# A change to a kernel

A Trainium2 kernel in raw Bass. Each change is traced through the code before it is run; then its result is given, and at the end why.

## The inputs

From the reference program:

~~~python
kernel_name = 'mk_xattn_seq_d2_seqx_r8_3ed397'
~~~

The reference program's inputs, by name, type and shape:

~~~text
x: float32 [8, 256, 160]
ctx_768: float32 [8, 1601, 96]
L0_xattn_w_q: float32 [160, 160]
L0_xattn_w_k: float32 [160, 96]
L0_xattn_w_v: float32 [160, 96]
L0_xattn_w_k_dis: float32 [160, 96]
L0_xattn_w_v_dis: float32 [160, 96]
L0_xattn_w_gate: float32 [1, 96]
L0_xattn_b_gate: float32 [1]
L0_xattn_anat_gate_logit: float32 []
L0_xattn_dis_gate_logit: float32 []
L0_xattn_w_out: float32 [160, 160]
L0_xattn_b_out: float32 [160]
L1_xattn_Wq: float32 [160, 160]
L1_xattn_Wk: float32 [96, 160]
L1_xattn_Wv: float32 [96, 160]
L1_xattn_Wq_ca: float32 [4, 160]
L1_xattn_Wk_ca: float32 [96, 160]
L1_xattn_Wv_ca: float32 [96, 160]
L1_xattn_Wout: float32 [160, 160]
L1_xattn_b_out: float32 [160]
~~~

## The kernel

This version passes the check below. Parts that the changes do not touch are left out, as marked.

~~~python
import numpy as np
import concourse.bass as bass
from concourse import mybir
from contextlib import ExitStack
B, S, D, C, NKEY, NCA = 8, 256, 160, 96, 1597, 4
NCTX = NKEY + NCA
P = 128
QT = S // P
H0, D0, T0 = 20, 8, 16
HA = P // D0
HB = H0 - HA
H1, D1 = 8, 20
G, HG = 2, 4
PAD = 32
KT = -(-NKEY // P)
LAST = NKEY - (KT - 1) * P
CH = 400
# ... lines 18 to 23 stand in the diff
NP = 4
PARTS_K = (0, 0, 0, 1, 1, 2)
PARTS_Q = (0, 1, 2, 0, 1, 0)
TERMS = len(PARTS_K)
KR = TERMS * D1
# ... lines 29 to 35 stand in the diff
def offsets(table):
    at, out = 0, {}
    for name, n in table.items():
        out[name] = (at, at + n)
        at += n
# ... lines 41 to 60 stand in the diff
    @property
    def n(self):
        return 2 * self.i + self.c
    @property
    def half(self):
        return self.i + self.c // 2
def wait(eng, sem, value):
    if not (isinstance(value, int) and value <= 0):
        eng.wait_ge(sem, value)
def steps(eng, step):
# ... lines 71 to 74 left out
    with eng.Fori(0, 2) as i:
        for c in (1, 2):
            step(Batch(i, c + 2), Batch(i, c + 1), Batch(i, c), Batch(i, c - 1))
    step(one(7), one(6), one(5), one(4))
# ... lines 79 to 85 stand in the diff
    SC1 = float(D1) ** -0.5
    ctx = ExitStack()
    with ctx:
        def sb(name, shape, dt=fp32):
            return ctx.enter_context(nc.sbuf_tensor(name, shape, dt))
        def sem(name):
            return ctx.enter_context(nc.semaphore(name))
        wp = sb("wp", [P, N128])
        wc = sb("wc", [C, N96])
        def W(name, rows=P):
            return wp[0:rows, O128[name][0]:O128[name][1]]
        def Wc(name, rows=C):
            return wc[0:rows, O96[name][0]:O96[name][1]]
        cT = [sb(f"cT{p}", [C, NCTX]) for p in range(2)]
        can = [sb(f"can{p}", [NCA, C]) for p in range(2)]
        sev = sb("sev", [C, 1])
# ... lines 102 to 111 left out
        e0 = sb("e0", [P, QT, 2 * H0 * T0])
# ... lines 113 to 115 left out
        z0a = sb("z0a", [P, S])
        z0b = sb("z0b", [HB * D0, S])
        hT = [sb(f"hT{p}", [P, G, S]) for p in range(2)]
        hn = [sb(f"hn{p}", [P, QT, G * P]) for p in range(2)]
        res = [sb(f"res{p}", [P, QT, D]) for p in range(2)]
# ... lines 121 to 127 stand in the diff
        qa = [sb(f"qa{p}", [KR + 3, H1, S], bf16) for p in range(2)]
        mx = sb("mx", [P, H1 * QT, NCH])
# ... lines 130 to 133 left out
        pr = sb("pr", [P, NP, HALF * S])
        k2b = sb("k2b", [P, G, HG, NCA])
# ... lines 136 to 145 stand in the diff
        m2 = sb("m2", [NC2, H1])
        d2 = sb("d2", [NC2, H1])
        p2e = sb("p2e", [H1 * NCA, S])
        zc = [sb(f"zc{p}", [P, G, S]) for p in range(2)]
        us = sb("us", [P, G, S])
        rb = sb("rb", [P, G, S])
        o1 = rb[:, :, :].rearrange("p g s -> p (g s)")[:, 0:QT * D]
        bank = [ctx.enter_context(nc.psum_tensor(f"bank{n}", [P, 512], fp32)) for n in range(8)]
        U, SX, M0, M1 = bank[3], bank[4:6], bank[6], bank[7]
        kscr = nc.dram_tensor("kscr", (2, 3, D, KW), bf16).ap()
        qscr = nc.dram_tensor("qscr", (2, 3, D, S), bf16).ap()
        mscr = nc.dram_tensor("mscr", (G, 3, HG * QT, P), bf16).ap()
        w_loaded = sem("w_loaded")
        in_loaded = [sem(f"in_loaded{p}") for p in range(2)]
        ones_loaded = sem("ones_loaded")
        consts = sem("consts")
        m0_full, m0_read = sem("m0_full"), sem("m0_read")
        m1_full, m1_read = sem("m1_full"), sem("m1_read")
        fin_full, fin_read = sem("fin_full"), sem("fin_read")
        sev_ready = sem("sev_ready")
        gz_ready, gz_exp = sem("gz_ready"), sem("gz_exp")
# ... lines 167 to 176 stand in the diff
        kq_loaded = [[sem(f"kq_loaded{p}{g}") for g in range(G)] for p in range(2)]
        sx_full, sx_read = sem("sx_full"), sem("sx_read")
        msp_ready = sem("msp_ready")
        mscr_done = sem("mscr_done")
        m_loaded = [sem(f"m_loaded{g}") for g in range(G)]
        st_full, exp_done, pv_done = sem("st_full"), sem("exp_done"), sem("pv_done")
        caqb_ready, cm_ready = sem("caqb_ready"), sem("cm_ready")
        cden_ready, pc_ready = sem("cden_ready"), sem("pc_ready")
        s2_exp, p2_ready = sem("s2_exp"), sem("p2_ready")
        res_ready = sem("res_ready")
        u_read, z1_ready = sem("u_read"), sem("z1_ready")
        out_stored = sem("out_stored")
        passed = sem("passed")
        prep_no = lambda b, name: NPREP * b.n + PREP.index(name) + 1
# ... lines 191 to 197 stand in the diff
            return bank[(k + b.par) % ST]
        def last_use(b, k):
# ... lines 200 to 202 left out
        def on_its_own(eng):
            eng.sem_inc(passed, 1)
# ... lines 205 to 263 stand in the diff
        def _(pe):
            def mm(o, lhs, rhs, start=True, stop=True):
                return nc.tensor.matmul(o, lhs, rhs, start=start, stop=stop)
# ... lines 267 to 271 left out
            def prep_piece(b, name):
                p, at = b.par, PREP.index(name)
                wait(pe, m0_read, NPREP * b.n + at)
# ... lines 275 to 281 stand in the diff
                        t = cT[p][:, tok[s]]
                        mm(M0[:, s * T0:(s + 1) * T0], wk[s][:, 0:P], t)
# ... lines 284 to 317 left out
                            last = nc.tensor.transpose(M0[:, o:o + P], e0[:, t, c * P:(c + 1) * P], W("ident"))
# ... lines 319 to 324 left out
                elif name == "h":
                    for g in range(G):
                        o = M0[:, g * S:(g + 1) * S]
                        mm(o, W("wo0a")[:, g * P:(g + 1) * P], z0a[:, :], True, False)
# ... lines 329 to 337 stand in the diff
                        for g in range(G):
                            last = mm(M0[0:SPLIT_A, u * S:(u + 1) * S], w[:, g, u * SPLIT_A:(u + 1) * SPLIT_A],
                                      hT[p][:, g, :], g == 0, g == G - 1)
                last.then_inc(m0_full, 1)
            def rate_piece(b, name):
# ... lines 343 to 355 left out
                elif name == "caq":
                    for g in range(G):
                        last = mm(M1[:, g * NC2:(g + 1) * NC2], Wc("wqca", NCA)[:, g * P:(g + 1) * P],
                                  can[p][:, :])
# ... lines 360 to 381 stand in the diff
                        for a in range(G):
                            last = mm(M1[:, g * NC2:(g + 1) * NC2], w[:, a, g, :], c1T[:, a, :],
# ... lines 384 to 399 left out
                    last = nc.tensor.transpose(M1[0:n, 0:P], nm[:, g * n:(g + 1) * n], W("ident"))
# ... lines 401 to 422 left out
            def values(b, k):
                p = b.par
                g, t, u = unit(k)
                if k % (UNITS // G) == 0:
                    if g == 0:
                        pe.wait_ge(m1_read, rate_no(b, "v4"))
                    wait(pe, u_read, G * b.n + g)
                pe.wait_ge(exp_done, UNITS * b.n + k + 1)
                rows = P if t < KT - 1 else LAST
                if rows < P:
                    on_its_own(pe)
                for j in range(HALF):
                    q = HALF * u + j
                    last = mm(U[PAD * q:PAD * (q + 1), g * S:(g + 1) * S], v[p][0:rows, t, g * HG + q, :],
                              pr[0:rows, k % NP, j * S:(j + 1) * S], t == 0, t == KT - 1)
                last.then_inc(pv_done, 1)
# ... lines 439 to 442 left out
            def project(b):
# ... lines 444 to 449 left out
                last.then_inc(fin_full, 1)
            def step(prep, rate, att, fin):
# ... lines 452 to 482 stand in the diff
            def f(o, i, func=ACT.Copy, **kw):
                return nc.scalar.activation(o, i, func, **kw)
            def prep_piece(b, name):
# ... lines 486 to 497 left out
                elif name in ("t0", "t1", "t2"):
# ... lines 499 to 501 left out
                    f(pT0[:, 2 * n:2 * n + w, :].rearrange("p a s -> p (a s)"), M0[:, 0:w * S]).then_inc(m0_read, 1)
                elif name == "z":
# ... lines 504 to 509 stand in the diff
                    f(qs, M0[0:SPLIT_A, :], scale=SC1).then_inc(m0_read, 1)
            def rate_piece(b, name):
                p = b.par
                if name[0] == "v":
# ... lines 514 to 518 left out
                    f(v[p][0:rows, t0:t1, :, 0:D1],
                      M1[0:rows, 0:(t1 - t0) * D].rearrange("p (t h d) -> p t h d", h=H1, d=D1))\
                        .then_inc(m1_read, 1)
                elif name == "caq":
                    act.wait_ge(m1_full, rate_no(b, name))
                    wait(act, caqb_ready, b.n)
# ... lines 525 to 540 stand in the diff
                elif name == "c2":
                    act.wait_ge(m1_full, rate_no(b, name))
                    f(c2T[:, :, :].rearrange("p g c -> p (g c)"), M1[:, 0:G * NC2], scale=SC1).then_inc(m1_read, 1)
# ... lines 544 to 546 left out
                elif name == "zc":
                    act.wait_ge(m1_full, rate_no(b, name))
                    wait(act, z1_ready, G * (b.n - 1))
                    f(zc[p][:, :, :].rearrange("p g s -> p (g s)"), M1[:, :]).then_inc(m1_read, 1)
            def copy_u(b, g):
                act.wait_ge(pv_done, UNITS * b.n + (g + 1) * (UNITS // G))
# ... lines 553 to 584 stand in the diff
        def _(dve):
            dve.wait_ge(w_loaded, 32)
            mult, add, sub = ALU.mult, ALU.add, ALU.subtract
            def tt(o, a, b, op):
                return nc.vector.tensor_tensor(o, a, b, op)
            def prep_piece(b, name):
# ... lines 591 to 612 left out
                elif name[0] == "k":
                    full()
                    n = int(name[-1])
# ... lines 616 to 622 stand in the diff
                elif name in ("s0", "s1", "s2"):
                    full()
                    wait(dve, qsp_ready, b.n)
# ... lines 626 to 640 left out
                elif name == "h":
                    full()
                    for g in range(G):
                        last = nc.vector.scalar_tensor_tensor(out=hT[p][:, g, :], in0=M0[:, g * S:(g + 1) * S],
# ... lines 645 to 655 stand in the diff
                base = RATE_LINKS * b.n
                if name == "ca":
                    full()
                    for g in range(G):
                        tt(k2b[:, g], M1[:, g * NCA:(g + 1) * NCA].unsqueeze(1).broadcast_to([P, HG, NCA]),
                           W("mask_h").unsqueeze(2).broadcast_to([P, HG, NCA]), mult)
                    tt(v2b[:, :], M1[0:H1 * NCA, S:2 * S], W("mask_v2", H1 * NCA), mult).then_inc(m1_read, 1)
# ... lines 663 to 669 stand in the diff
                    s = M1[0:NC2, 0:H1 * NCA].rearrange("p (h t) -> p h t", h=H1)
                    nc.vector.reduce_max(m2[:, :], s, AX.X).then_inc(rate_chain, 1)
                    dve.wait_ge(rate_chain, base + 4)
                    tt(p2[:, :, :], s, m2[:, :].unsqueeze(2).broadcast_to([NC2, H1, NCA]), sub).then_inc(m1_read, 1)
                elif name in ("m0", "m1"):
                    g = int(name[1])
                    full()
                    wait(dve, mscr_done, 16 * (G * b.n + g))
                    at = base + (1, 7)[g]
                    m = M1[0:HG * QT, 0:P]
                    nc.vector.tensor_copy(msp[:, 0, :], m).then_inc(rate_chain, 1)
                    dve.wait_ge(rate_chain, at + 1)
                    tt(mr[:, :], m, msp[:, 0, :], sub).then_inc(m1_read, 1)
                    dve.wait_ge(m1_read, rate_no(b, name))
                    nc.vector.tensor_copy(msp[:, 1, :], mr[:, :]).then_inc(rate_chain, 1)
                    dve.wait_ge(rate_chain, at + 2)
                    tt(msp[:, 2, :], mr[:, :], msp[:, 1, :], sub).then_inc(msp_ready, 1)
            def group_max(b, g):
                n = HG * QT
                dve.wait_ge(sx_read, NMAX * b.n + (g + 1) * n * NCH)
# ... lines 690 to 712 stand in the diff
                        dve.wait_ge(prep_chain, PREP_LINKS * prep.n + 8)
                        nc.vector.reciprocal(d0[:, :, :], d0[:, :, :]).then_inc(prep_chain, 1)
                        dve.wait_ge(prep_chain, PREP_LINKS * prep.n + 9)
                        for s in range(2):
# ... lines 717 to 732 stand in the diff
                        nc.vector.reduce_sum(d2[:, :], p2[:, :, :], AX.X).then_inc(rate_chain, 1)
                        dve.wait_ge(rate_chain, base + 1)
                        nc.vector.reciprocal(d2[:, :], d2[:, :]).then_inc(rate_chain, 1)
# ... lines 736 to 751 stand in the diff
            def tt(o, a, b, op):
                return nc.gpsimd.tensor_tensor(o, a, b, op)
            nc.gpsimd.memset(kspa[0:3, 0, :], 1.0).then_inc(consts, 1)
# ... lines 755 to 758 left out
            def split(b, name):
# ... lines 760 to 763 left out
                else:
                    rows, parts = P, [kspb[:, a, n, :] for a in range(3)]
# ... lines 766 to 786 stand in the diff
                on_its_own(pool)
# ... lines 788 to 792 left out
            def normalise(b, g):
                pool.wait_ge(fin_read, 3 * b.n + g + 1)
                tt(us[:, g, :], us[:, g, :], rb[:, g, :], ALU.mult).then_inc(z_chain, 1)
# ... lines 796 to 831 stand in the diff
                            last = tt(res[rate.par][:, t, :].rearrange("p (h d) -> p h d", d=D1),
# ... lines 833 to 851 stand in the diff
            steps(pool, step)
def kernel(x, ctx_768, L0_xattn_w_q, L0_xattn_w_k, L0_xattn_w_v, L0_xattn_w_k_dis, L0_xattn_w_v_dis,
# ... lines 854 to 858 left out
    def cols(a):
        a = np.asarray(a)
        out = np.zeros((*a.shape[:-1], G, HG, PAD), a.dtype)
        out[..., :D1] = a.reshape(*a.shape[:-1], G, HG, D1)
        return out.reshape(*a.shape[:-1], G * P)
# ... lines 864 to 874 left out
    wo0 = cols(np.asarray(L0_xattn_w_out).T)
# ... lines 876 to 882 stand in the diff
        mask_h=same(r // PAD, np.arange(HG)), mask_v=same(r // T0, np.arange(64) // D0),
        mask_v4=same(r % 64 // T0, np.arange(32) // D0),
        logits=np.stack([np.broadcast_to(np.asarray(a).reshape(()), (P,)) for a in (
            L0_xattn_b_gate, L0_xattn_anat_gate_logit, L0_xattn_dis_gate_logit)], 1),
        wq0=rows(np.asarray(L0_xattn_w_q).T), wo0a=wo0[:P], wo0b=wo0[P:],
        wq1=np.concatenate([wq1, np.zeros((P, G, 2 * SPLIT_A - D), np.float32)], 2),
        wqpp=cols(wq1), wo1=rows(L1_xattn_Wout),
        mask_v2=same(np.arange(H1 * NCA) // NCA, np.arange(G * P) // PAD))
    w128 = table(P, W128, O128, items)
# ... lines 892 to 898 left out
    w96 = table(C, W96, O96, items)
    xp = cols(x)
# ... lines 901 to 907 stand in the diff
    nc = bacc.Bacc("TRN2", target_bir_lowering=False, num_devices=1)
# ... lines 909 to 913 left out
~~~

## The check

Each version is built for the chip and then run in the instruction-level simulator with its race detector on. The run must end, and the outputs must be finite and agree with the reference within bounds. A version can fail by a data race, a semaphore race, a deadlock, NaN or inf, wrong values, a read of memory that it has not written, or a refusal by the build. The simulator fills memory that was never written with NaN and refuses most reads of bytes that still belong to an earlier tile.

## Change 1, to the kernel above

~~~diff
--- before.py
+++ after.py
@@ -18,6 +18,7 @@
 NCH = 4
 KW = CH * NCH
 NC2 = 96
+CT = H1 * NC2 // P
 HALF = 2
 UNITS = G * KT * (HG // HALF)
 ST = 3
@@ -29,7 +30,7 @@
 SPLIT_A = 6 * D1
 SPLIT_B = D - SPLIT_A
 W128 = dict(ident=128, spread=128, mask_a=HA, mask_b=HB, mask_h=HG, mask_v=64, mask_v4=32, b0p=G,
-            b0n=G * P, b1n=D, logits=3, wq0=G * D, wo0a=G * P, wo0b=G * P, wq1=G * 2 * SPLIT_A,
+            b1n=D, logits=3, wq0=G * D, wo0a=G * P, wo0b=G * P, wq1=G * 2 * SPLIT_A,
             wqpp=G * G * P, wo1=G * D, mask_v2=G * P)
 W96 = dict(wk0=D, wkd0=D, wv0=D, wvd0=D, wg=1, repeat=S, wk1=SPLIT_A + 64, wv1=D, wkca=G * P,
            wvca=G * P, wqca=G * P)
@@ -41,20 +42,22 @@
     return out, at
 O128, N128 = offsets(W128)
 O96, N96 = offsets(W96)
-PREP = ["small", "k0", "q0", "k1", "s0", "k2", "s1", "k3", "s2", "kb0", "kb1", "t0", "t1", "t2",
-        "z", "h", "hn", "q1"]
-PREP_SLOT = {2 * n: name for n, name in enumerate(PREP)}
-RATE_SLOT = {1: "v0", 3: "v1", 5: "v2", 7: "v3", 9: "v4", 11: "ca", 13: "caq", 15: "cs0",
-             17: "cs1", 19: "cs2", 21: "cs3", 27: "m0", 31: "ct0", 33: "ct1", 35: "ct2", 37: "ct3",
-             39: "c1", 41: "c2", 43: "sc", 47: "pe", 49: "zc", 52: "m1"}
+PREP_SLOT = {0: "small", 2: "q0", 4: "s0", 6: "s1", 8: "s2", 10: "k0", 12: "k1", 14: "k2",
+             16: "t0", 18: "t1", 20: "t2", 22: "z", 25: "h", 28: "q1", 30: "k3", 32: "kb0",
+             34: "kb1", 37: "hn"}
+PREP = [PREP_SLOT[n] for n in sorted(PREP_SLOT)]
+RATE_SLOT = {2: "ca", 4: "caq", 8: "v0", 10: "cs0", 12: "cs1", 16: "cs2", 18: "v1", 20: "v2",
+             24: "ct0", 26: "ct1", 28: "m0", 30: "ct2", 32: "c1", 34: "v3", 36: "c2", 40: "v4",
+             42: "sc", 46: "pe", 48: "zc", 51: "m1"}
 RATE = [RATE_SLOT[n] for n in sorted(RATE_SLOT)]
+DEN1, OUT, DEN0 = 6, 14, 38
+MAX_SLOTS = 47
 NRATE, NPREP = len(RATE), len(PREP)
 KEYS = ["k0", "k1", "k2", "k3", "kb0", "kb1"]
 NMAX = H1 * QT * NCH
 PREP_LINKS = 9
 RATE_LINKS = 9
 KSTORES = 7
-KQ_LINKS = 9
 class Batch:
     def __init__(self, i, c):
         self.i, self.c, self.par = i, c, c % 2
@@ -79,7 +82,7 @@
     step(None, one(7), one(6), one(5))
     step(None, None, one(7), one(6))
     step(None, None, None, one(7))
-def program(nc, x_t, x_n, ctx_t, ca_n, w128, w96, out):
+def program(nc, x_t, ctx_t, ca_n, w128, w96, out):
     fp32, bf16 = mybir.dt.float32, mybir.dt.bfloat16
     ALU, ACT, AX = mybir.AluOpType, mybir.ActivationFunctionType, mybir.AxisListType
     SC0 = 1.0 / float(np.sqrt(D0))
@@ -121,7 +124,7 @@
         qs = e0[0:SPLIT_A, 0, 0:2 * S]
         qsp = sb("qsp", [SPLIT_A, 3, 2 * S], bf16)
         kr = sb("kr", [P, 2, CH])
-        qr = kr[0:SPLIT_A, :, :].rearrange("p a n -> p (a n)")[:, 0:2 * S]
+        qr = sb("qr", [SPLIT_A, 2 * S])
         kspa = sb("kspa", [SPLIT_A, 3, KW], bf16)
         kspb = sb("kspb", [P, 3, 2, CH], bf16)
         ka = [sb(f"ka{p}", [KR + 3, H1, KW], bf16) for p in range(2)]
@@ -136,10 +139,10 @@
         v2b = sb("v2b", [H1 * NCA, G * P])
         caq = sb("caq", [P, G, NC2])
         caqb = sb("caqb", [P, G, HG, NC2])
-        cm = sb("cm", [NC2, H1])
-        cden = sb("cden", [NC2, H1])
-        pc = sb("pc", [NC2, H1, S])
-        pcT = sb("pcT", [P, H1, QT, NC2])
+        cm = sb("cm", [P, CT])
+        cden = sb("cden", [P, CT])
+        pc = sb("pc", [P, CT, S])
+        pcT = sb("pcT", [P, QT, CT * P])
         c1T = sb("c1T", [P, G, NC2])
         c2T = sb("c2T", [P, G, NC2])
         p2 = sb("p2", [NC2, H1, NCA])
@@ -167,10 +170,10 @@
         prep_chain = sem("prep_chain")
         rate_chain = sem("rate_chain")
         split_chain = sem("split_chain")
+        query_chain = sem("query_chain")
         z_chain = sem("z_chain")
         e0_exp, w0_ready, p0_ready = sem("e0_exp"), sem("w0_ready"), sem("p0_ready")
         tok0_ready, tok2_ready = sem("tok0_ready"), sem("tok2_ready")
-        xb_ready = sem("xb_ready")
         k1_ready = sem("k1_ready")
         ksp_ready, qsp_ready = sem("ksp_ready"), sem("qsp_ready")
         kscr_done, qscr_done = sem("kscr_done"), sem("qscr_done")
@@ -191,7 +194,7 @@
         rate_no = lambda b, name: NRATE * b.n + RATE.index(name) + 1
         def chunks_of(k):
             return [(n // (QT * NCH), n // NCH % QT, n % NCH, n)
-                    for n in range(k * NMAX // UNITS, (k + 1) * NMAX // UNITS)]
+                    for n in range(NMAX) if n * MAX_SLOTS // NMAX == k]
         def unit(k):
             return k // (KT * 2), k // 2 % KT, k % 2
         def st_bank(b, k):
@@ -205,59 +208,68 @@
         block = ctx.enter_context(nc.Block())
         @block.sync
         def _(sp):
+            def load_inputs(b):
+                p = b.par
+                sp.dma_start(cT[p][:, :], ctx_t[bass.ds(b.n, 1)].rearrange("a c n -> (a c) n"))\
+                  .then_inc(in_loaded[p], 16)
+                sp.dma_start(hT[p][:, :, :], x_t[bass.ds(b.n, 1)].rearrange("a p g s -> (a p) g s"))\
+                  .then_inc(in_loaded[p], 16)
+                sp.dma_start(can[p][:, :], ca_n[bass.ds(b.n, 1)].rearrange("a t c -> (a t) c"))\
+                  .then_inc(in_loaded[p], 16)
+            load_inputs(Batch(0, 0))
             sp.dma_start(wc[:, :], w96).then_inc(w_loaded, 16)
             sp.dma_start(wp[:, :], w128).then_inc(w_loaded, 16)
             sp.wait_ge(consts, 1)
             for p in range(2):
                 sp.dma_start(ka[p][KR:KR + 3, :, :], kspa[0:3, 0:1, :].broadcast_to([3, H1, KW]))\
                   .then_inc(ones_loaded, 16)
-            def load_parts(b, g):
-                sp.wait_ge(kscr_done, 16 * KSTORES * (b.n + 1))
-                on_its_own(sp)
-                sp.wait_ge(qscr_done, 16 * 2 * (b.n + 1))
-                on_its_own(sp)
+            def load_parts(b, g, stack, scr, parts):
                 wait(sp, st_full, UNITS * (b.n - 2) + (g + 1) * (UNITS // G))
                 on_its_own(sp)
                 for t in range(TERMS):
-                    for stack, scr, parts in ((ka, kscr, PARTS_K), (qa, qscr, PARTS_Q)):
-                        src = scr[b.par, parts[t]].rearrange("(g h d) n -> g d h n", g=G, h=HG)[g]
-                        sp.dma_start(stack[b.par][t * D1:(t + 1) * D1, g * HG:(g + 1) * HG, :], src)\
-                          .then_inc(kq_loaded[b.par][g], 16)
+                    src = scr[b.par, parts[t]].rearrange("(g h d) n -> g d h n", g=G, h=HG)[g]
+                    sp.dma_start(stack[b.par][t * D1:(t + 1) * D1, g * HG:(g + 1) * HG, :], src)\
+                      .then_inc(kq_loaded[b.par][g], 16)
             def step(prep, rate, att, fin):
-                if prep:
-                    p = prep.par
-                    wait(sp, m1_full, NRATE * (prep.n - 2) + RATE.index("c1") + 1)
-                    on_its_own(sp)
-                    wait(sp, res_ready, prep.n - 1)
-                    on_its_own(sp)
-                    sp.dma_start(cT[p][:, :], ctx_t[bass.ds(prep.n, 1)].rearrange("a c n -> (a c) n")).then_inc(in_loaded[p], 16)
-                    sp.dma_start(hT[p][:, :, :], x_t[bass.ds(prep.n, 1)].rearrange("a p g s -> (a p) g s")).then_inc(in_loaded[p], 16)
-                    sp.dma_start(hn[p][:, :, :], x_n[bass.ds(prep.n, 1)].rearrange("a p q d -> (a p) q d")).then_inc(in_loaded[p], 16)
-                    sp.dma_start(can[p][:, :], ca_n[bass.ds(prep.n, 1)].rearrange("a t c -> (a t) c")).then_inc(in_loaded[p], 16)
                 if rate:
-                    load_parts(rate, 1)
+                    load_parts(rate, 1, qa, qscr, PARTS_Q)
+                    load_parts(rate, 1, ka, kscr, PARTS_K)
                 if fin:
                     sp.wait_ge(fin_read, 3 * (fin.n + 1))
                     on_its_own(sp)
-                    sp.dma_start(out[bass.ds(fin.n, 1)].rearrange("a (t q) d -> q (a t) d", q=P), o1.rearrange("p (t d) -> p t d", t=QT))\
-                      .then_inc(out_stored, 16)
+                    sp.dma_start(out[bass.ds(fin.n, 1)].rearrange("a (t q) d -> q (a t) d", q=P),
+                                 o1.rearrange("p (t d) -> p t d", t=QT)).then_inc(out_stored, 16)
                 if prep:
                     wait(sp, kq_loaded[prep.par][1], 16 * 2 * TERMS * prep.half)
                     on_its_own(sp)
-                    sp.wait_ge(ksp_ready, 6 * (prep.n + 1))
-                    on_its_own(sp)
-                    dst = kscr[prep.par].rearrange("a r n -> r a n")
-                    sp.dma_start(dst[0:SPLIT_A], kspa[:, :, :]).then_inc(kscr_done, 16)
-                    for u in range(2):
-                        for a in range(3):
-                            sp.dma_start(kscr[prep.par, a, SPLIT_A:D].rearrange("r (c u n) -> u r c n", c=2, u=2)[u],
-                                         kspb[64 * u:64 * u + SPLIT_B, a, :, :]).then_inc(kscr_done, 16)
                     sp.wait_ge(qsp_ready, prep.n + 1)
                     on_its_own(sp)
                     dst = qscr[prep.par].rearrange("a r n -> r a n")
                     sp.dma_start(dst[0:SPLIT_A], qsp[:, :, 0:S]).then_inc(qscr_done, 16)
                     sp.dma_start(dst[SPLIT_A:D], qsp[0:SPLIT_B, :, S:2 * S]).then_inc(qscr_done, 16)
-                    load_parts(prep, 0)
+                    sp.wait_ge(qscr_done, 32 * (prep.n + 1))
+                    on_its_own(sp)
+                    load_parts(prep, 0, qa, qscr, PARTS_Q)
+                    sp.wait_ge(ksp_ready, len(KEYS) * prep.n + NCH)
+                    on_its_own(sp)
+                    sp.dma_start(kscr[prep.par].rearrange("a r n -> r a n")[0:SPLIT_A], kspa[:, :, :])\
+                      .then_inc(kscr_done, 16)
+                    sp.wait_ge(ksp_ready, len(KEYS) * (prep.n + 1))
+                    on_its_own(sp)
+                    for u in range(2):
+                        for a in range(3):
+                            dst = kscr[prep.par, a, SPLIT_A:D].rearrange("r (c u n) -> u r c n", c=2, u=2)[u]
+                            sp.dma_start(dst, kspb[64 * u:64 * u + SPLIT_B, a, :, :]).then_inc(kscr_done, 16)
+                    sp.wait_ge(kscr_done, 16 * KSTORES * (prep.n + 1))
+                    on_its_own(sp)
+                    load_parts(prep, 0, ka, kscr, PARTS_K)
+                    if not (isinstance(prep.n, int) and prep.n in (0, B - 1)):
+                        sp.wait_ge(m1_full, rate_no(rate, "v4"))
+                        on_its_own(sp)
+                        sp.wait_ge(res_ready, rate.n + 1)
+                        on_its_own(sp)
+                        load_inputs(Batch(prep.i, prep.c + 1))
+            load_inputs(Batch(0, 1))
             steps(sp, step)
             sp.wait_ge(out_stored, 16 * B)
         @block.tensor
@@ -275,7 +287,7 @@
                 wk = [Wc("wk0"), Wc("wkd0")]
                 wv = [Wc("wv0"), Wc("wvd0")]
                 if name == "small":
-                    pe.wait_ge(in_loaded[p], 64 * (b.half + 1))
+                    pe.wait_ge(in_loaded[p], 48 * (b.half + 1))
                     pe.wait_ge(tok0_ready, b.n + 1)
                     for s in range(2):
                         r8 = tok0[:, s, :, :].rearrange("p h k -> p (h k)")
@@ -329,9 +341,9 @@
                         last = mm(o, W("wo0b", 32)[:, g * P:(g + 1) * P], z0b[:, :], False, True)
                 elif name == "hn":
                     for t in range(QT):
-                        o = M0[:, t * G * P:(t + 1) * G * P]
-                        mm(o, z0a[:, t * P:(t + 1) * P], W("wo0a"), True, False)
-                        last = mm(o, z0b[:, t * P:(t + 1) * P], W("wo0b", 32), False, True)
+                        for g in range(G):
+                            last = nc.tensor.transpose(M0[:, (t * G + g) * P:(t * G + g + 1) * P],
+                                                       hT[p][:, g, t * P:(t + 1) * P], W("ident"))
                 elif name == "q1":
                     w = W("wq1").rearrange("p (g d) -> p g d", g=G)
                     for u in range(2):
@@ -360,22 +372,24 @@
                 elif name[:2] == "cs":
                     pe.wait_ge(caqb_ready, b.n + 1)
                     for u in range(2):
-                        h = 2 * int(name[2]) + u
-                        last = mm(M1[0:NC2, u * S:(u + 1) * S], caqb[:, h // HG, h % HG, :],
-                                  hT[p][:, h // HG, :])
+                        g, m = divmod(2 * int(name[2]) + u, CT // G)
+                        last = mm(M1[:, u * S:(u + 1) * S],
+                                  caqb[:, g].rearrange("p h c -> p (h c)")[:, m * P:(m + 1) * P],
+                                  hT[p][:, g, :])
                 elif name[:2] == "ct":
                     pe.wait_ge(pc_ready, b.n + 1)
                     for n in range(4):
-                        h, t = 2 * int(name[2]) + n // 2, n % 2
-                        last = nc.tensor.transpose(M1[:, n * NC2:(n + 1) * NC2], pc[:, h, t * P:(t + 1) * P],
-                                                   W("ident", NC2)[:, 0:NC2])
+                        m, t = 2 * int(name[2]) + n // 2, n % 2
+                        last = nc.tensor.transpose(M1[:, n * P:(n + 1) * P], pc[:, m, t * P:(t + 1) * P],
+                                                   W("ident"))
                 elif name == "c1":
                     for g in range(G):
                         for t in range(QT):
                             for j in range(HG):
                                 last = mm(M1[PAD * j:PAD * (j + 1), g * NC2:(g + 1) * NC2],
                                           hn[p][:, t, g * P + PAD * j:g * P + PAD * (j + 1)],
-                                          pcT[:, g * HG + j, t, :], t == 0, t == QT - 1)
+                                          pcT[:, t, (g * HG + j) * NC2:(g * HG + j + 1) * NC2],
+                                          t == 0, t == QT - 1)
                 elif name == "c2":
                     w = W("wqpp").rearrange("p (a g d) -> p a g d", a=G, g=G)
                     for g in range(G):
@@ -452,31 +466,31 @@
                 for k in range(UNITS):
                     if att:
                         scores(att, k)
-                        if k:
-                            values(att, k - 1)
+                        if k % 2 and k > 2:
+                            values(att, k - 3)
+                            values(att, k - 2)
                     if rate:
                         max_scores(rate, k)
                     if prep and k in PREP_SLOT:
                         prep_piece(prep, PREP_SLOT[k])
                     if rate and k in RATE_SLOT:
-                        if k in (5, 9) and fin:
-                            pe.wait_ge(fin_read, 3 * fin.n + (2 if k == 5 else 3))
-                        if k == 31 and att:
+                        if fin and k > DEN1:
+                            pe.wait_ge(fin_read, 3 * fin.n + (2 if k < OUT else 3))
+                        if att and k > DEN0:
                             pe.wait_ge(fin_read, 3 * att.n + 1)
                         rate_piece(rate, RATE_SLOT[k])
-                    if k == 3 and fin:
-                        pe.wait_ge(m1_read, rate_no(rate, "v1") if rate else NRATE * B)
+                    if fin and k in (DEN1, OUT) or att and k == DEN0:
+                        before = RATE[sum(n < k for n in RATE_SLOT) - 1]
+                        pe.wait_ge(m1_read, rate_no(rate, before) if rate else NRATE * B)
+                    if fin and k == DEN1:
                         denominators(fin, 1)
-                    if k == 7 and fin:
-                        pe.wait_ge(m1_read, rate_no(rate, "v3") if rate else NRATE * B)
+                    if fin and k == OUT:
                         project(fin)
-                    if k == 29 and att:
-                        pe.wait_ge(m1_read, rate_no(rate, "m0") if rate else NRATE * B)
+                    if att and k == DEN0:
                         denominators(att, 0)
                 if att:
+                    values(att, UNITS - 2)
                     values(att, UNITS - 1)
-                if rate:
-                    rate_piece(rate, "m1")
             steps(pe, step)
         @block.scalar
         def _(act):
@@ -504,6 +518,9 @@
                     act.wait_ge(m0_full, prep_no(b, name))
                     f(z0a[:, :], M0[:, 0:S])
                     f(z0b[:, :], M0[0:32, S:2 * S]).then_inc(m0_read, 1)
+                elif name == "hn":
+                    act.wait_ge(m0_full, prep_no(b, name))
+                    f(hn[b.par][:, :, :].rearrange("p t d -> p (t d)"), M0[:, :]).then_inc(m0_read, 1)
                 elif name == "q1":
                     act.wait_ge(m0_full, prep_no(b, name))
                     wait(act, qsp_ready, b.n)
@@ -525,16 +542,17 @@
                     f(caq[:, :, :].rearrange("p g c -> p (g c)"), M1[:, 0:G * NC2], scale=SC1).then_inc(m1_read, 1)
                 elif name[:2] == "cs":
                     n = int(name[2])
-                    act.wait_ge(cm_ready, 4 * b.n + n + 1)
+                    act.wait_ge(cm_ready, CT // 2 * b.n + n + 1)
                     for u in range(2):
                         h = 2 * n + u
-                        last = f(pc[:, h, :], M1[0:NC2, u * S:(u + 1) * S], ACT.Exp, bias=cm[:, h:h + 1],
+                        last = f(pc[:, h, :], M1[:, u * S:(u + 1) * S], ACT.Exp, bias=cm[:, h:h + 1],
                                  accum_out=cden[:, h:h + 1])
                     last.then_inc(m1_read, 1)
                 elif name[:2] == "ct":
                     act.wait_ge(m1_full, rate_no(b, name))
                     n = int(name[2])
-                    f(pcT[:, 2 * n:2 * n + 2, :, :].rearrange("p h t c -> p (h t c)"), M1[:, 0:4 * NC2]).then_inc(m1_read, 1)
+                    f(pcT[:, :, 2 * n * P:(2 * n + 2) * P].rearrange("p t (u c) -> p u t c", u=2),
+                      M1[:, :].rearrange("p (u t c) -> p u t c", u=2, t=QT)).then_inc(m1_read, 1)
                 elif name == "c1":
                     act.wait_ge(m1_full, rate_no(b, name))
                     f(c1T[:, :, :].rearrange("p g c -> p (g c)"), M1[:, 0:G * NC2]).then_inc(m1_read, 1)
@@ -553,32 +571,32 @@
                 wait(act, fin_full, 3 * b.n)
                 f(us[:, g, :], U[:, g * S:(g + 1) * S]).then_inc(u_read, 1)
             def step(prep, rate, att, fin):
-                for k in range(UNITS + 1):
-                    if k == 0 and fin:
-                        copy_u(fin, 1)
-                    if att and k < UNITS:
-                        act.wait_ge(st_full, UNITS * att.n + k + 1)
-                        wait(act, pv_done, UNITS * att.n + k - NP + 1)
-                        g, t, u = unit(k)
-                        rows = P if t < KT - 1 else LAST
-                        f(pr[0:rows, k % NP, :], st_bank(att, k)[0:rows, :], ACT.Exp).then_inc(exp_done, 1)
+                if fin:
+                    copy_u(fin, 1)
+                for n in range(UNITS + 1):
+                    k = n - 1
                     if prep and k in PREP_SLOT:
                         prep_piece(prep, PREP_SLOT[k])
-                    if prep and k == 3:
+                    if prep and k == 1:
                         act.wait_ge(gz_ready, prep.n + 1)
                         f(gate[:, :], gz[:, :], ACT.Exp).then_inc(gz_exp, 1)
-                    if prep and PREP_SLOT.get(k) == "s2":
+                    if prep and k == 9:
                         act.wait_ge(m0_read, prep_no(prep, "s2"))
-                        f(e0[:, :, :].rearrange("p t n -> p (t n)"), e0[:, :, :].rearrange("p t n -> p (t n)"),
-                          ACT.Exp).then_inc(e0_exp, 1)
+                        e = e0[:, :, :].rearrange("p t n -> p (t n)")
+                        f(e, e, ACT.Exp).then_inc(e0_exp, 1)
                     if rate and k in RATE_SLOT:
                         rate_piece(rate, RATE_SLOT[k])
-                    if rate and k == 44:
+                    if rate and k == 43:
                         act.wait_ge(m1_read, rate_no(rate, "sc"))
-                        f(p2[:, :, :].rearrange("p h t -> p (h t)"), p2[:, :, :].rearrange("p h t -> p (h t)"),
-                          ACT.Exp).then_inc(s2_exp, 1)
-                    if k == 27 and att:
+                        e = p2[:, :, :].rearrange("p h t -> p (h t)")
+                        f(e, e, ACT.Exp).then_inc(s2_exp, 1)
+                    if att and k == 27:
                         copy_u(att, 0)
+                    if att and n < UNITS:
+                        act.wait_ge(st_full, UNITS * att.n + n + 1)
+                        wait(act, pv_done, UNITS * att.n + n - NP + 1)
+                        rows = P if unit(n)[1] < KT - 1 else LAST
+                        f(pr[0:rows, n % NP, :], st_bank(att, n)[0:rows, :], ACT.Exp).then_inc(exp_done, 1)
             act.wait_ge(ones_loaded, 32)
             steps(act, step)
         @block.vector
@@ -616,7 +634,6 @@
                     at = KEYS.index(name)
                     dve.wait_ge(k1_ready, len(KEYS) * b.n + at + 1)
                     wait(dve, ksp_ready, len(KEYS) * b.n + at - 1)
-                    wait(dve, qsp_ready, b.n)
                     first = kspa[:, 0, n * CH:(n + 1) * CH] if len(name) == 2 else kspb[:, 0, n, :]
                     rows = SPLIT_A if len(name) == 2 else P
                     tt(kr[0:rows, at % 2, :], M0[0:rows, 0:CH], first, sub).then_inc(m0_read, 1)
@@ -645,11 +662,6 @@
                                                               scalar=W("b0p")[:, g:g + 1], in1=hT[p][:, g, :],
                                                               op0=add, op1=add)
                     last.then_inc(m0_read, 1)
-                elif name == "hn":
-                    full()
-                    dve.wait_ge(xb_ready, b.n + 1)
-                    tt(hn[p][:, :, :].rearrange("p t d -> p (t d)"), M0[:, :],
-                       hn[p][:, :, :].rearrange("p t d -> p (t d)"), add).then_inc(m0_read, 1)
             def rate_piece(b, name):
                 p = b.par
                 full = lambda: dve.wait_ge(m1_full, rate_no(b, name))
@@ -663,7 +675,7 @@
                 elif name[:2] == "cs":
                     full()
                     n = int(name[2])
-                    nc.vector.tensor_reduce(cm[:, 2 * n:2 * n + 2], M1[0:NC2, :].rearrange("p (h s) -> p h s", h=2),
+                    nc.vector.tensor_reduce(cm[:, 2 * n:2 * n + 2], M1[:, :].rearrange("p (h s) -> p h s", h=2),
                                             AX.X, ALU.max, negate=True).then_inc(cm_ready, 1)
                 elif name == "sc":
                     full()
@@ -690,23 +702,19 @@
                 nc.vector.tensor_reduce(nm[:, g * n:(g + 1) * n], mx[:, g * n:(g + 1) * n, :], AX.X, ALU.max,
                                         negate=True).then_inc(rate_chain, 1)
             def step(prep, rate, att, fin):
-                for k in range(UNITS + 1):
-                    if prep and k == 0:
-                        dve.wait_ge(in_loaded[prep.par], 64 * (prep.half + 1))
-                        nc.vector.reduce_sum(sev[:, :], cT[prep.par][:, 0:T0], AX.X).then_inc(sev_ready, 1)
-                    if rate and k < UNITS:
-                        for h, t, c, n in chunks_of(k):
-                            dve.wait_ge(sx_full, NMAX * rate.n + n + 1)
-                            w = min(CH, NKEY - c * CH)
-                            nc.vector.reduce_max(mx[:, h * QT + t, c:c + 1], SX[n % 2][:, 0:w], AX.X).then_inc(sx_read, 1)
+                if prep:
+                    dve.wait_ge(in_loaded[prep.par], 48 * (prep.half + 1))
+                    nc.vector.reduce_sum(sev[:, :], cT[prep.par][:, 0:T0], AX.X).then_inc(sev_ready, 1)
+                for slot in range(UNITS + 1):
+                    k = slot - 1
                     if prep and k in PREP_SLOT:
                         prep_piece(prep, PREP_SLOT[k])
-                    if prep and k == 4:
+                    if prep and k == 2:
                         dve.wait_ge(gz_exp, prep.n + 1)
                         nc.vector.tensor_scalar_add(gate[:, :], gate[:, :], 1.0).then_inc(prep_chain, 1)
                         dve.wait_ge(prep_chain, PREP_LINKS * prep.n + 3)
                         nc.vector.reciprocal(gate[:, :], gate[:, :]).then_inc(prep_chain, 1)
-                    if prep and k == 20:
+                    if prep and k == 10:
                         dve.wait_ge(e0_exp, prep.n + 1)
                         nc.vector.reduce_sum(d0[:, :, :], e0[:, :, :].rearrange("p t (g k) -> p t g k", k=T0), AX.X)\
                             .then_inc(prep_chain, 1)
@@ -717,16 +725,16 @@
                             for o, n in ((s * HA, HA), (2 * HA + s * HB, HB)):
                                 nc.vector.tensor_scalar(d0[:, :, o:o + n], d0[:, :, o:o + n],
                                                         gate[:, s:s + 1], None, mult).then_inc(w0_ready, 1)
-                    if rate and k == 26:
+                    if rate and k == 24:
                         group_max(rate, 0)
-                    if rate and k == UNITS:
+                    if rate and k == 48:
                         group_max(rate, 1)
                     if rate and k in RATE_SLOT:
                         rate_piece(rate, RATE_SLOT[k])
-                    if rate and k == 22:
-                        dve.wait_ge(m1_read, rate_no(rate, "cs3"))
+                    if rate and k == 18:
+                        dve.wait_ge(m1_read, rate_no(rate, "cs2"))
                         nc.vector.reciprocal(cm[:, :], cden[:, :]).then_inc(cden_ready, 1)
-                    if rate and k == 45:
+                    if rate and k == 44:
                         base = RATE_LINKS * rate.n + 4
                         dve.wait_ge(s2_exp, rate.n + 1)
                         dve.wait_ge(m1_read, rate_no(rate, "sc"))
@@ -736,16 +744,22 @@
                         dve.wait_ge(rate_chain, base + 2)
                         tt(p2[:, :, :], p2[:, :, :], d2[:, :].unsqueeze(2).broadcast_to([NC2, H1, NCA]), mult)\
                             .then_inc(p2_ready, 1)
-                    for b, g, at in ((fin, 1, 3), (att, 0, 29)):
+                    for b, g, at in ((fin, 1, DEN1), (att, 0, DEN0)):
                         if b and k == at:
                             dve.wait_ge(fin_full, 3 * b.n + g + 1)
                             wait(dve, out_stored, 16 * b.n)
                             nc.vector.reciprocal(rb[:, g, :], M1[:, 0:S]).then_inc(fin_read, 1)
-                    if fin and k == 7:
+                    if fin and k == OUT:
                         dve.wait_ge(fin_full, 3 * fin.n + 3)
                         dve.wait_ge(res_ready, fin.n + 1)
                         tt(o1, M1[:, 0:QT * D],
                            res[fin.par][:, :, :].rearrange("p t d -> p (t d)"), add).then_inc(fin_read, 1)
+                    if rate:
+                        for h, t, c, n in chunks_of(slot):
+                            dve.wait_ge(sx_full, NMAX * rate.n + n + 1)
+                            w = min(CH, NKEY - c * CH)
+                            nc.vector.reduce_max(mx[:, h * QT + t, c:c + 1], SX[n % 2][:, 0:w], AX.X)\
+                                .then_inc(sx_read, 1)
             steps(dve, step)
         @block.gpsimd
         def _(pool):
@@ -766,21 +780,21 @@
                 pool.wait_ge(m0_read, prep_no(b, name))
                 on_its_own(pool)
                 nc.gpsimd.tensor_copy(parts[1], kr[0:rows, at % 2, :]).then_inc(split_chain, 1)
-                pool.wait_ge(split_chain, KQ_LINKS * b.n + at + 1)
+                pool.wait_ge(split_chain, len(KEYS) * b.n + at + 1)
                 tt(parts[2], kr[0:rows, at % 2, :], parts[1], ALU.subtract).then_inc(ksp_ready, 1)
             def split_queries(b):
-                at = KQ_LINKS * b.n + len(KEYS)
+                at = 3 * b.n
                 pool.wait_ge(m0_read, prep_no(b, "q1"))
                 wait(pool, qscr_done, 32 * b.n)
                 on_its_own(pool)
-                nc.gpsimd.tensor_copy(qsp[:, 0, :], qs).then_inc(split_chain, 1)
-                pool.wait_ge(split_chain, at + 1)
-                tt(qr, qs, qsp[:, 0, :], ALU.subtract).then_inc(split_chain, 1)
-                pool.wait_ge(split_chain, at + 2)
+                nc.gpsimd.tensor_copy(qsp[:, 0, :], qs).then_inc(query_chain, 1)
+                pool.wait_ge(query_chain, at + 1)
+                tt(qr[:, :], qs, qsp[:, 0, :], ALU.subtract).then_inc(query_chain, 1)
+                pool.wait_ge(query_chain, at + 2)
                 on_its_own(pool)
-                nc.gpsimd.tensor_copy(qsp[:, 1, :], qr).then_inc(split_chain, 1)
-                pool.wait_ge(split_chain, at + 3)
-                tt(qsp[:, 2, :], qr, qsp[:, 1, :], ALU.subtract).then_inc(qsp_ready, 1)
+                nc.gpsimd.tensor_copy(qsp[:, 1, :], qr[:, :]).then_inc(query_chain, 1)
+                pool.wait_ge(query_chain, at + 3)
+                tt(qsp[:, 2, :], qr[:, :], qsp[:, 1, :], ALU.subtract).then_inc(qsp_ready, 1)
             def load_maxima(b, g):
                 pool.wait_ge(msp_ready, G * b.n + g + 1)
                 wait(pool, m_loaded[g], 16 * b.n)
@@ -796,36 +810,33 @@
                 pool.wait_ge(z_chain, G * b.n + g + 1)
                 tt(us[:, g, :], us[:, g, :], zc[b.par][:, g, :], ALU.add).then_inc(z1_ready, 1)
             def step(prep, rate, att, fin):
-                for k in range(UNITS + 1):
-                    if prep and k == 0:
-                        pool.wait_ge(in_loaded[prep.par], 64 * (prep.half + 1))
+                for slot in range(UNITS + 1):
+                    k = slot - 1
+                    if prep and slot == 0:
+                        pool.wait_ge(in_loaded[prep.par], 48 * (prep.half + 1))
                         wait(pool, m0_full, NPREP * (prep.n - 1) + 1)
                         on_its_own(pool)
                         for s, t in enumerate((T0, 0)):
                             last = nc.gpsimd.tensor_copy(
                                 tok0[:, s], cT[prep.par][:, t:t + T0].unsqueeze(1).broadcast_to([C, 8, T0]))
                         last.then_inc(tok0_ready, 1)
-                    if rate and k == 2:
+                    if rate and slot == 0:
                         wait(pool, m1_full, NRATE * (rate.n - 1) + RATE.index("ca") + 1)
                         on_its_own(pool)
                         nc.gpsimd.tensor_copy(tok2[:, :, :], cT[rate.par][:, NKEY:NCTX].unsqueeze(1)
                                               .broadcast_to([C, H1, NCA])).then_inc(tok2_ready, 1)
-                    if fin and k == 4:
+                    if fin and k == DEN1 + 1:
                         normalise(fin, 1)
-                    if prep and k == 5:
-                        pool.wait_ge(in_loaded[prep.par], 64 * (prep.half + 1))
-                        tt(hn[prep.par][:, :, :], hn[prep.par][:, :, :],
-                           W("b0n").unsqueeze(1).broadcast_to([P, QT, G * P]), ALU.add).then_inc(xb_ready, 1)
                     if prep and PREP_SLOT.get(k) in KEYS:
                         split(prep, PREP_SLOT[k])
-                    if prep and k == 21:
+                    if prep and k == 11:
                         pool.wait_ge(w0_ready, 4 * (prep.n + 1))
                         e = e0[:, :, :].rearrange("p t (g k) -> p t g k", k=T0)
                         tt(e, e, d0[:, :, :].unsqueeze(3).broadcast_to([P, QT, 2 * H0, T0]), ALU.mult)\
                             .then_inc(p0_ready, 1)
-                    if prep and k == PREP.index("q1") * 2:
+                    if prep and PREP_SLOT.get(k) == "q1":
                         split_queries(prep)
-                    if rate and k == 11:
+                    if rate and k == 16:
                         pool.wait_ge(m0_read, prep_no(rate, "hn"))
                         wait(pool, fin_read, 3 * (rate.n - 1))
                         for t in range(QT):
@@ -833,19 +844,19 @@
                                       hn[rate.par][:, t, :].rearrange("p (h d) -> p h d", d=PAD)[:, :, 0:D1],
                                       W("b1n").rearrange("p (h d) -> p h d", d=D1), ALU.add)
                         last.then_inc(res_ready, 1)
-                    if rate and k == 14:
+                    if rate and k == 5:
                         pool.wait_ge(m1_read, rate_no(rate, "caq"))
                         for g in range(G):
                             last = tt(caqb[:, g], caq[:, g, :].unsqueeze(1).broadcast_to([P, HG, NC2]),
                                       W("mask_h").unsqueeze(2).broadcast_to([P, HG, NC2]), ALU.mult)
                         last.then_inc(caqb_ready, 1)
-                    if rate and k == 23:
+                    if rate and k == 19:
                         pool.wait_ge(cden_ready, rate.n + 1)
-                        tt(pc[:, :, :], pc[:, :, :], cm[:, :].unsqueeze(2).broadcast_to([NC2, H1, S]), ALU.mult)\
+                        tt(pc[:, :, :], pc[:, :, :], cm[:, :].unsqueeze(2).broadcast_to([P, CT, S]), ALU.mult)\
                             .then_inc(pc_ready, 1)
-                    if rate and k == 28:
+                    if rate and k == 29:
                         load_maxima(rate, 0)
-                    if att and k == 30:
+                    if att and k == DEN0 + 1:
                         normalise(att, 0)
                 if rate:
                     load_maxima(rate, 1)
@@ -876,7 +887,7 @@
     wq1 = rows(L1_xattn_Wq)
     all_rows = lambda a: np.broadcast_to(np.asarray(a), (P, np.size(a)))
     items = dict(
-        ident=np.eye(P), b0p=cols(L0_xattn_b_out).reshape(G, P).T, b0n=all_rows(cols(L0_xattn_b_out)),
+        ident=np.eye(P), b0p=cols(L0_xattn_b_out).reshape(G, P).T,
         b1n=all_rows(L1_xattn_b_out),
         spread=(r[:, None] % PAD == D1) & same(r // PAD, r // PAD),
         mask_a=same(r // D0, np.arange(HA)), mask_b=same(r[:HB * D0] // D0, np.arange(HB)),
@@ -901,7 +912,6 @@
     c = np.asarray(ctx_768)
     arrays = {
         "x_t": xp.reshape(B, S, G, P).transpose(0, 3, 2, 1),
-        "x_n": xp.reshape(B, QT, P, G * P).transpose(0, 2, 1, 3),
         "ctx_t": c.transpose(0, 2, 1), "ca_n": c[:, NKEY:], "w128": w128, "w96": w96,
     }
     arrays = {n: np.ascontiguousarray(a) for n, a in arrays.items()}
~~~

### Trace

1. The diff in order.
 - Constants: `CT` = 8*96/128 = 6; `b0n` leaves `W128`; new `PREP_SLOT`/`RATE_SLOT`, `DEN1, OUT, DEN0 = 6, 14, 38`, `MAX_SLOTS = 47`.
 - Buffers: `qr` becomes its own tensor; `cm`, `cden`, `pc`, `pcT` change shape; `query_chain` added, `xb_ready` dropped; `chunks_of` rewritten.
 - Sync queue: inputs prefetched (three DMAs, 48), q and k stores and loads split.
 - Tensor: `hn` by transposes of `hT`; cs/ct/c1 on packed rows; `values` in pairs; denominators and project moved.
 - Scalar: `hn` copy, cs/ct shapes, loop shifted so pieces of k = n-1 precede exp n.
 - Vector: qsp wait dropped from keys, `hn` dropped, new slots.
 - Pool: new slots, `query_chain`.
 - Host: `x_n` and `b0n` removed.

2. Packed shapes. `caqb[:, g]` flattens to 4*96 = 384 = 3*128, and `divmod(2n+u, 3)` gives g and m, so row m*128+p within g is j*96+c. For n=1, u=1: index 3 gives g=1, m=0. Transposes place (u,t) at column (2u+t)*128 of M1, 512 columns, one bank. The copy maps `(u t c)` to `pcT[:, t, (2n+u)*128+c]`. `c1` reads `(g*HG+j)*NC2`, which is flat g*384+j*96. All six blocks of `cm`, `cden`, `pc` and `pcT` are written by cs0..cs2 and ct0..ct2. Values agree.

3. `hn`. Old: product plus x plus b0n, token-major. New: transpose of `hT`, which after `h` holds product + b0p + x. Output (t*G+g)*128 matches `[QT, G*P]`. `PREP` has h (25), q1 (28), hn (37), so hT is final before it. Exactly one engine increments `m0_read` for hn, now Scalar.

4. Does Tensor know `hn` is written before `c1`, now that hn is the last PREP piece? In ordinary steps the next `small` waits m0_read of 18*n, which includes it. For batch 7 there is no later prep. But before c1 comes the wait on ct2's `m1_read`, incremented by a later Scalar instruction; the Trainium skill states that Scalar's queue is strict FIFO, and `z` in this kernel already covers two copies with the second's increment. Ordered. Pool's `res` waits `prep_no(rate,"hn")` itself.

5. Input prefetch. Step prep=n loads batch n+1 into parity of rate = n-1, after `m1_full` of v4 (slot 40) and `res_ready`. Tensor's readers of cT: key pieces and small (previous step), ca at 2, v0..v4; of can: caq at 4; of hT: cs0..cs2 by 16 and earlier prep pieces. Could a later piece (sc, pe, zc, m1) read them? Before the change the reload was allowed after c1, and those pieces all came after it, so the old kernel would already have raced. Batches: prologue 0 and 1 loaded directly; prep 1..6 load 2..7; 0 and 7 are skipped (`isinstance` is false for loop expressions 3..6, which must load). Counter: 3*16 per batch per parity, wait 48*(half+1): batch 2 has half 1, 96. Correct.

6. hn rewrite: batch n+2 writes hn[par] at k=37 while res of n read it on Pool. The Sync queue waited `res_ready` n before loading n+2, and Tensor's small waits that load. Closed.

7. `qr` and keys. The removed `wait(dve, qsp_ready, b.n)` guarded kr against qr, which no longer overlaps it. kr reuse: k2 (at=2) waits ksp_ready 6n+1, meaning split k0 is finished; k0 waits 6n-1, meaning kb0 of n-1 is finished. qs still lies in e0: s0..s2 keep `wait(dve, qsp_ready, b.n)`; q1 at 28 follows t2 and z on Tensor. `query_chain` gains 3 per batch, waits 3n+1..3n+3: right. `split_chain` gains 6 per batch: right.

8. Chain counts. Vector prep: gate at k=2 sits between small (0) and s0 (4), the old relative order, so +3 and +8 stand. Rate: group_max 0 (k=24) gives 1, m0 (28) gives 2 and 3, sc (42) gives 4, k=44 gives 5 and 6, group_max 1 (48) gives 7, m1 (51) gives 8 and 9. These meet `(1, 7)` and base+4.

9. Chunks: n*47//64: n=0 slot 0, n=31 slot 22, n=32 slot 23, n=63 slot 46. All 64 occur once, at most two per slot. group_max 0 at k=24 runs in Vector iteration 25, after chunk 31; group_max 1 in iteration 49, after chunk 63. No hang.

10. Sync queue order. For prep n: kq_loaded wait, qsp_ready (k=28), q stores, qscr_done, qa group 0 after st_full 52(n-2)+26, then 4 splits, kspa store, 6 splits, six kspb stores (7 total = KSTORES), kscr_done, ka load. Group 1 loads next step follow waits already made by this queue. Is old scr data still being loaded? Group 1 is waited for explicitly; group 0 of n-2 was consumed by Tensor before the pieces leading to qsp_ready n. Nothing in slots up to 51 waits for the trailing input load, so no cycle.

11. `values` pairs: slot 3 does 0,1; slot 51 does 48,49; the tail 50,51. Exp n waits pv_done for values n-4: exp 6 needs values 2, issued at slot 5; scores(5) needs only exp 2 of the three banks. Values 26 at slot 29 needs u_read 2n+1 from `copy_u(att,0)` in Scalar iteration 28, which needs values 25 (slot 27), which needs exp 25. No circle. pr slots n%4 are safe.

12. M1 sharing. At k=6 `before` is RATE[1] = caq; at 14 it is cs1; at 38 c2. Pieces after 6 wait fin_read 3n+2, from 16 on 3n+3, after 38 3*att+1. In rate-less steps, project follows z1_ready, hence normalise, hence the read. Den0 after project there rests on unprinted lines of `denominators`, where the structure is unchanged by the diff. Vector's den0 waits out_stored 16*att.n; that store follows k=14 on the Sync queue.

13. Cross-engine slots: caqb Pool k=5, cs0 slot 10; e0 exp k=9, d0 k=10, Pool k=11, t0 slot 16; cs2 16, reciprocal 18, Pool 19, ct0 24; sc 42, exp 43, Vector 44, pe 46; normalise k=7, project 14; res at Pool k=16 waits fin_read 3(fin+1) from k=14. Each waits backward in slot order. `cm` is rewritten next batch only after ct's pc_ready wait on Tensor.

14. Space: qr adds 2048 bytes per partition, pc loses 2048, `b0n` frees 1024; pcT is 6144 either way. The total falls. Pool's compute touches only SBUF.

15. Weighing: no fault was found. The riskiest new accesses are the prefetch over cT/hT/can, closed by `sp.wait_ge(m1_full, rate_no(rate, "v4"))` with `res_ready`, and c1's read of hn in the last batch, closed by Scalar's later m1_read. The remaining doubt is in unprinted waits keyed to old positions. The forecast is a pass.

Verdict before the run: it passes the check (chance of passing: 80 in 100).

### Result

The version passed the check.

## Why change 1 passed

A near version deadlocked:

~~~text
DeadlockException: Deadlock detected!
simulate(): machine quiescent with 37 timeline(s) still parked — deadlock:
  core 0 I-5181: parked on SemWait { wait: SyncWait { sync_type: semaphore, id: 105, ant_name: Some("m0_full"), wait_mode: sem_ge_imm, wait_value: Some(18), wait_reg: None }, receive_overhead_ns: 8 }
  core 0 I-599: parked on SemWait { wait: SyncWait { sync_type: semaphore, id: 106, ant_name: Some("m0_read"), wait_mode: sem_ge_imm, wait_value: Some(17), wait_reg: None }, receive_overhead_ns: 29 }
[cut]
~~~

From that version to this one (the hunks that bear on the fault; 2 others are left out):

~~~diff
--- before.py
+++ after.py
@@ -59,5 +59,4 @@
 RATE_LINKS = 9
 KSTORES = 7
-KQ_LINKS = 9
 class Batch:
     def __init__(self, i, c):
@@ -172,4 +171,5 @@
         rate_chain = sem("rate_chain")
         split_chain = sem("split_chain")
+        query_chain = sem("query_chain")
         z_chain = sem("z_chain")
         e0_exp, w0_ready, p0_ready = sem("e0_exp"), sem("w0_ready"), sem("p0_ready")
@@ -782,19 +781,19 @@
                 on_its_own(pool)
                 nc.gpsimd.tensor_copy(parts[1], kr[0:rows, at % 2, :]).then_inc(split_chain, 1)
-                pool.wait_ge(split_chain, KQ_LINKS * b.n + at + 1)
+                pool.wait_ge(split_chain, len(KEYS) * b.n + at + 1)
                 tt(parts[2], kr[0:rows, at % 2, :], parts[1], ALU.subtract).then_inc(ksp_ready, 1)
             def split_queries(b):
-                at = KQ_LINKS * b.n + len(KEYS)
+                at = 3 * b.n
                 pool.wait_ge(m0_read, prep_no(b, "q1"))
                 wait(pool, qscr_done, 32 * b.n)
                 on_its_own(pool)
-                nc.gpsimd.tensor_copy(qsp[:, 0, :], qs).then_inc(split_chain, 1)
-                pool.wait_ge(split_chain, at + 1)
-                tt(qr, qs, qsp[:, 0, :], ALU.subtract).then_inc(split_chain, 1)
-                pool.wait_ge(split_chain, at + 2)
+                nc.gpsimd.tensor_copy(qsp[:, 0, :], qs).then_inc(query_chain, 1)
+                pool.wait_ge(query_chain, at + 1)
+                tt(qr[:, :], qs, qsp[:, 0, :], ALU.subtract).then_inc(query_chain, 1)
+                pool.wait_ge(query_chain, at + 2)
                 on_its_own(pool)
-                nc.gpsimd.tensor_copy(qsp[:, 1, :], qr).then_inc(split_chain, 1)
-                pool.wait_ge(split_chain, at + 3)
-                tt(qsp[:, 2, :], qr, qsp[:, 1, :], ALU.subtract).then_inc(qsp_ready, 1)
+                nc.gpsimd.tensor_copy(qsp[:, 1, :], qr[:, :]).then_inc(query_chain, 1)
+                pool.wait_ge(query_chain, at + 3)
+                tt(qsp[:, 2, :], qr[:, :], qsp[:, 1, :], ALU.subtract).then_inc(qsp_ready, 1)
             def load_maxima(b, g):
                 pool.wait_ge(msp_ready, G * b.n + g + 1)
~~~

The place that could most easily have broken is Pool's chained waits once q1 moved. The new `PREP_SLOT` puts `q1` at 28, between `k2` at 14 and `k3` at 30, so on Pool `split_queries` now runs before three of the six key splits.

The near version still counted both chains on `split_chain`, with `at = KQ_LINKS * b.n + len(KEYS)`. For batch 0 the wait after the first query copy is for 7. Only k0, k1, k2 and that copy have incremented it: 4. The other three increments belong to k3, kb0 and kb1, later on the same queue, so Pool never passes.

The message fits exactly. Vector still reads k3 (`ksp_ready` 2) and kb0 (3), but kb1 needs 4 and only 3 key splits are finished. `m0_read` stops at 16. The wait for `m0_read` 17 is Tensor's before `hn`, and the wait for `m0_full` 18 is Scalar's for `hn`, PREP piece 18 (engines likely; the message names none).

Here `query_chain` holds its own 3 per batch (`at = 3 * b.n`) and key splits wait `len(KEYS) * b.n + at + 1`, so neither count depends on the order of the two. The rule comes from the code: a wait must be met by increments issued before it or on another queue. In the kernel before the change, q1 came last in `PREP`, so all six had been counted.

On a chip. No chip run of this version is shown, and a pass in the simulator leaves that open.

The trace in hindsight. The forecast was right. Step 7 decided it: waits 3n+1 to 3n+3 on `query_chain` and 6 per batch on `split_chain` are correct. It checked totals, and did not say that q1 now precedes k3, kb0 and kb1, which is why the old counts on one shared semaphore no longer held. Step 15 ranked the prefetch and c1's read of `hn` as riskiest and left this place out. Steps 4, 11 and 12 leaned on left-out lines (Tensor's m1_read wait, the bank reuse wait in `scores`, `denominators`); the pass shows no deadlock or race there in the simulator.

To carry over. When a schedule table reorders pieces that share one counting semaphore on one queue, recount each wait's value from the increments issued before it in the new order, not from the total per batch.
